# A change to a kernel

A Trainium2 kernel in raw Bass. Each change is traced through the code before it is run; then its result is given, and at the end why.

## The inputs

From the reference program:

~~~python
kernel_name = 'mk_decoder_preln_d2_seqx_r8_0bd736'
~~~

The reference program's inputs, by name, type and shape:

~~~text
x: float32 [16, 256, 128]
ctx_512: float32 [16, 64, 64]
L0_attn_in_proj_w: float32 [512, 128]
L0_attn_conv_w: float32 [256, 1, 4]
L0_attn_conv_b: float32 [256]
L0_attn_x_proj_w: float32 [40, 256]
L0_attn_dt_proj_w: float32 [256, 8]
L0_attn_dt_proj_b: float32 [256]
L0_attn_A_log: float32 [256, 16]
L0_attn_D: float32 [256]
L0_attn_out_proj_w: float32 [128, 256]
L0_attn_gate_w: float32 [8, 128]
L0_attn_w1: float32 [8, 512, 128]
L0_attn_w2: float32 [8, 128, 512]
L0_xattn_Wk: float32 [128, 128]
L0_xattn_bk: float32 [128]
L0_xattn_Wq: float32 [128, 128]
L0_xattn_bq: float32 [128]
L0_xattn_Wv: float32 [128, 128]
L0_xattn_bv: float32 [128]
L0_xattn_Wck: float32 [64, 128]
L0_xattn_bck: float32 [128]
L0_xattn_Wcq: float32 [128, 128]
L0_xattn_bcq: float32 [128]
L0_xattn_Wcv: float32 [64, 128]
L0_xattn_bcv: float32 [128]
L0_xattn_Wp: float32 [128, 128]
L0_xattn_bp: float32 [128]
L0_ffn_clip_x: float32 [1]
L0_ffn_clip_down: float32 [1]
L0_ffn_w_gate: float32 [352, 128]
L0_ffn_w_up: float32 [352, 128]
L0_ffn_w_down: float32 [128, 352]
L1_attn_w_in: float32 [128, 128]
L1_attn_w_out: float32 [128, 128]
L1_attn_w_gate: float32 [128, 128]
L1_attn_b_gate: float32 [128]
L1_attn_log_decay: float32 [64]
L1_attn_frequency: float32 [64]
L1_attn_coupling: float32 [4, 16, 16]
L1_attn_w_mlp1: float32 [512, 128]
L1_attn_b_mlp1: float32 [512]
L1_attn_w_mlp2: float32 [128, 512]
L1_attn_b_mlp2: float32 [128]
L1_attn_ln1_g: float32 [128]
L1_attn_ln1_b: float32 [128]
L1_attn_ln2_g: float32 [128]
L1_attn_ln2_b: float32 [128]
L1_xattn_ln1_g: float32 [128]
L1_xattn_ln1_b: float32 [128]
L1_xattn_ln2_g: float32 [128]
L1_xattn_ln2_b: float32 [128]
L1_xattn_a1_wq: float32 [16, 128, 32]
L1_xattn_a1_wk: float32 [16, 128, 32]
L1_xattn_a1_wv: float32 [16, 128, 32]
L1_xattn_a1_li1_w: float32 [512, 128]
L1_xattn_a1_li1_b: float32 [128]
L1_xattn_a1_lnx_g: float32 [128]
L1_xattn_a1_lnx_b: float32 [128]
L1_xattn_a1_lny_g: float32 [128]
L1_xattn_a1_lny_b: float32 [128]
L1_xattn_a1_ln3_g: float32 [128]
L1_xattn_a1_ln3_b: float32 [128]
L1_xattn_a1_li2_w: float32 [128, 512]
L1_xattn_a1_li2_b: float32 [512]
L1_xattn_a1_li3_w: float32 [512, 128]
L1_xattn_a1_li3_b: float32 [128]
L1_xattn_a2_wq: float32 [16, 128, 32]
L1_xattn_a2_wk: float32 [16, 64, 32]
L1_xattn_a2_wv: float32 [16, 64, 32]
L1_xattn_a2_li1_w: float32 [512, 128]
L1_xattn_a2_li1_b: float32 [128]
L1_xattn_a2_lnx_g: float32 [128]
L1_xattn_a2_lnx_b: float32 [128]
L1_xattn_a2_lny_g: float32 [64]
L1_xattn_a2_lny_b: float32 [64]
L1_xattn_a2_ln3_g: float32 [128]
L1_xattn_a2_ln3_b: float32 [128]
L1_xattn_a2_li2_w: float32 [128, 512]
L1_xattn_a2_li2_b: float32 [512]
L1_xattn_a2_li3_w: float32 [512, 128]
L1_xattn_a2_li3_b: float32 [128]
L1_ffn_Wr: float32 [8, 128]
L1_ffn_W1: float32 [8, 512, 128]
L1_ffn_W2: float32 [8, 128, 256]
~~~

## The kernel

This version passes the check below. Parts that the changes do not touch are left out, as marked.

~~~python
import itertools
import math
from contextlib import ExitStack
import concourse.bass as bass
from concourse import mybir
F32 = mybir.dt.float32
BF16 = mybir.dt.bfloat16
I32 = mybir.dt.int32
U32 = mybir.dt.uint32
ACT = mybir.ActivationFunctionType
ALU = mybir.AluOpType
AX_X = mybir.AxisListType.X
P = 128
NB, L = 16, 256
NT = NB * L // P
TB = L // P
C = 128
# ... lines 18 to 21 left out
def wait(eng, sem, value):
    if isinstance(value, int) and value <= 0:
        return
    eng.wait_ge(sem, value)
# ... lines 26 to 33 left out
class Steps:
# ... lines 35 to 38 left out
    def begin(self, turn):
        if isinstance(turn, int):
            if self.origin is None:
# ... lines 42 to 46 left out
        else:
            if self.origin is None:
# ... lines 49 to 73 left out
    def sb(self, name, shape, dt=F32):
        return self.ctx.enter_context(self.nc.sbuf_tensor(self.prefix + name, shape, dt))
# ... lines 76 to 153 left out
    def __init__(self, sc, ring=NT):
# ... lines 155 to 165 left out
def mamba(nc, xres, rt, ident, dram, mtag, store):
    NS, NP = 16, 8
    CH = 2 * NP
# ... lines 169 to 175 left out
    xs, _, filled = store
    first12, second, map_row, map_own, idx = rt.first, rt.second, rt.map_row, rt.map_own, rt.idx
    with ExitStack() as ctx:
        sc = Scope(nc, ctx, "s1_")
# ... lines 180 to 192 left out
        stat = sc.sb("stat", [P, NT, 8])
        var = sc.sb("var", [P, NT, 1])
        nmean = sc.sb("nmean", [P, NT])
# ... lines 196 to 202 stand in the diff
        xnT = sc.sb("xnT", [P, TAPS - 1 + L])
        u = [sc.sb(f"u{s}", [P, 2, L]) for s in range(2)]
        sres = [sc.sb(f"sres{s}", [P, TB, 256]) for s in range(2)]
# ... lines 206 to 228 left out
        before = sc.sb("before", [P, P])
# ... lines 230 to 263 left out
        turnP, outP = resP[:, 0, :], endsP[:, 1, :].rearrange("p (g c) -> p g c", g=TB)
        names = ("weights", "zeroed", "setup", "step", "h_ready", "xn_ready", "rr_ready", "turned",
                 "xnT_ready", "projected", "u_ready", "u_used", "sres_ready", "dbl_ready", "dt_copied", "bct_ready",
                 "pool_step", "pre_ready", "mag_ready", "em_ready", "lg_ready", "pos_ready",
                 "delta_ready", "du_ready", "du_turned", "duT_ready", "wb_ready", "wb_act", "wb_vec", "decayed", "fed", "scanned", "c_ready", "prodded",
                 "summed", "gated", "y_turned", "yT_ready",
                 "out_ready", "oss_ready", "orr_ready", "x2_ready", "kept", "means", "shifts", "grown", "taps", "skips",
                 "consts", "rturned", "rowT_ready", "logits", "lgs_ready", "doubled", "chosen", "split", "shared", "ranked", "slotted",
                 "run_ready", "counted", "route_step")
        S = {n: sc.sem(n) for n in names}
# ... lines 274 to 297 left out
        def _(pool):
# ... lines 299 to 306 left out
            def front(t):
                pool.wait_ge(S["means"], 2 if t == 0 else 4)
                wait(pool, S["xn_ready"], t)
                nc.gpsimd.tensor_tensor(norm.rstd[:], rows(var, t), norm.power[:], ALU.pow).then_inc(norm.rstd_ready, 1)
                pool.wait_ge(norm.rstd_ready, t + 1)
                rstd = norm.rstd[:, :, 0]
                nc.gpsimd.tensor_tensor(shift[:], cols(nmean, t), rstd, ALU.mult).then_inc(S["shifts"], 1)
                st.do(nc.gpsimd.tensor_tensor(ss[:], rows(stat, t)[:, :, 7], rstd, ALU.mult))
                st.do(nc.gpsimd.tensor_tensor(ss[:], ss[:], rstd, ALU.mult))
                st.done(nc.gpsimd.tensor_tensor(rr[:], ss[:], norm.power[:, :, 0], ALU.pow))
                st.hold(spare)
                nc.gpsimd.tensor_scalar(rr[:], rr[:], 1e12 * math.sqrt(C), None, ALU.min).then_inc(S["rr_ready"], 1)
            def weigh(t, s, p):
                if p == 0:
                    pool.wait_ge(S["duT_ready"], t + 1)
                    pool.wait_ge(S["bct_ready"], t + 1)
                wait(pool, S["fed"], CH * (t - 1) + 2 * p + 2)
                for n in (2 * p,):
                    ins = nc.gpsimd.tensor_tensor(wb[:, n, :, :], duT[:], bct[s][:, :, n:n + 1].to_broadcast([P, TB, 256]), ALU.mult)
                ins.then_inc(S["wb_ready"], 1)
# ... lines 327 to 332 left out
            def grow(t):
                pool.wait_ge(S["h_ready"], t + 1)
                nc.gpsimd.tensor_tensor(rows(xres, t), rows(xres, t), h[:], ALU.add).then_inc(S["grown"], 1)
# ... lines 336 to 347 left out
                st.hold(spare)
                nc.gpsimd.tensor_scalar(orr[:], orr[:], 1e12, math.sqrt(C), ALU.min, ALU.mult).then_inc(S["orr_ready"], 1)
            front(0)
# ... lines 351 to 356 stand in the diff
            pool.iota(first12[:, :, C], pattern=[[1, NT]], base=0, channel_multiplier=NT, **exact).then_inc(S["consts"], 1)
            pool.iota(turn_w[:], pattern=[[0, E], [XW, CAP // XW]], base=0, channel_multiplier=0, **exact).then_inc(S["consts"], 1)
            pool.iota(tile_no[:], pattern=[[1, J], [0, E]], base=0, channel_multiplier=0, **exact).then_inc(S["consts"], 1)
# ... lines 360 to 366 left out
            def sets(lump, lo, hi):
                if lump == 0 and lo == 0:
                    pool.wait_ge(filled, 32 * BLANKS)
                pool.wait_ge(S["doubled"], 2 * lump + 2)
                pool.wait_ge(S["shared"], 2 * lump + 2)
                pool.wait_ge(S["slotted"], lump + 1)
                for i in range(lump * T + lo, lump * T + hi):
                    rt.send(nc, xs, i)
            for t in range(NB):
                s = t % 2
# ... lines 377 to 396 stand in the diff
                if t == NB - 1:
                    sets(lot, 2, T)
                elif lot is not None and k < 2:
                    sets(lot, 3 * k + 2, 3 * k + 3)
            root_out(NB - 1)
        @block.scalar
        def _(ac):
            def norm_in(t):
                ac.wait_ge(S["shifts"], t + 1)
                wait(ac, S["grown"], t)
                for g in range(TB):
                    ins = nc.scalar.activation(h[:, g, :], row2(xres, t, g), ACT.Identity, bias=shift[:, g:g + 1],
                                               scale=norm.rstd[:, g, :])
                ins.then_inc(S["h_ready"], 1)
            def unit(t, s):
# ... lines 412 to 420 stand in the diff
                wait(ac, S["orr_ready"], t)
                for g in range(TB):
                    ins = nc.scalar.activation(osq[:, g, :], outP[:, g, :], ACT.Square, accum_out=oss[:, g:g + 1])
                ins.then_inc(S["oss_ready"], 1)
            def store(t):
                ac.wait_ge(S["orr_ready"], t + 1)
                if routed(t + 1) is not None:
                    ac.wait_ge(S["slotted"], routed(t + 1) + 1)
                for g in range(TB):
                    ins = nc.scalar.activation(row2(first12, t, g)[:, 0:C], outP[:, g, :], ACT.Copy, scale=orr[:, g:g + 1])
                ins.then_inc(S["x2_ready"], 1)
# ... lines 432 to 438 left out
            def shares(lump):
# ... lines 440 to 444 left out
                for k in range(2):
                    nc.scalar.activation(first12[:, lump * T:lump * T + T, C + 1] if k == 0 else second[:, :, C + 1], apart[:], ACT.Sigmoid, scale=1.0 - 2.0 * k
                                         ).then_inc(S["shared"], 1)
            def turn_in(t):
                ac.wait_ge(S["turned"], t + 1)
                wait(ac, S["projected"], 2 * t)
                nc.scalar.activation(xnT[:, TAPS - 1:], turnP, ACT.Copy).then_inc(S["xnT_ready"], 1)
            def front(t, s):
                ac.wait_ge(S["projected"], 2 * t + 1)
                wait(ac, S["u_used"], t - 1)
                for c in range(2):
                    ins = nc.scalar.activation(u[s][:, c, :], xmP[:, c, :], ACT.Silu, bias=convb[:, c:c + 1])
                ins.then_inc(S["u_ready"], 1)
                ac.wait_ge(S["projected"], 2 * t + 2)
                wait(ac, S["gated"], t - 1)
                nc.scalar.activation(sres[s][:], gresP, ACT.Silu).then_inc(S["sres_ready"], 1)
            def steps_out(t, s):
                ac.wait_ge(S["dbl_ready"], t + 1)
                nc.scalar.activation(dtT[:], dtP, ACT.Copy).then_inc(S["dt_copied"], 1)
                wait(ac, S["c_ready"], NP * (t - 1))
                wait(ac, S["wb_ready"], NP * (t - 1))
                wait(ac, S["wb_vec"], NP // 2 * (t - 1))
                nc.scalar.activation(bct[s][:], bctP, ACT.Copy).then_inc(S["bct_ready"], 1)
            def soft(t):
                ac.wait_ge(S["pre_ready"], t + 1)
                wait(ac, S["delta_ready"], t)
                wait(ac, S["pos_ready"], t)
                for c in range(2):
                    nc.scalar.activation(mag[:, c, :], xmP[:, c, :], ACT.Abs, bias=dtb[:, c:c + 1]
                                         ).then_inc(S["mag_ready"], 1)
                ac.wait_ge(S["mag_ready"], 4 * t + 2)
                nc.scalar.activation(em[:], mag[:], ACT.Exp, scale=-1.0).then_inc(S["em_ready"], 1)
                for c in range(2):
                    nc.scalar.activation(pos[:, c, :], xmP[:, c, :], ACT.Relu, bias=dtb[:, c:c + 1]
                                         ).then_inc(S["mag_ready"], 1)
# ... lines 480 to 482 left out
            def weigh(t, s, p):
                ac.wait_ge(S["duT_ready"], t + 1)
                ac.wait_ge(S["bct_ready"], t + 1)
                wait(ac, S["fed"], CH * (t - 1) + 2 * p + 2)
                n = 2 * p + 1
                for g in range(TB):
                    ins = nc.scalar.activation(wb[:, n, g, :], duT[:, g, :], ACT.Copy, scale=bct[s][:, g, n:n + 1])
                ins.then_inc(S["wb_act"], 1)
            def decays(t, p):
                if p == 0:
                    ac.wait_ge(S["delta_ready"], t + 1)
                    if t == 0:
                        ac.wait_ge(S["setup"], 2)
                        ac.wait_ge(S["zeroed"], 3)
                for c in range(2):
                    wait(ac, S["scanned"], CH * (t - 1) + 2 * p + c + 1)
                    for n in (2 * p, 2 * p + 1):
                        ins = nc.scalar.activation(decay[c][:, n, 1:], delta[:, c, 1:], ACT.Exp, scale=aneg[:, c, n:n + 1])
                    ins.then_inc(S["decayed"], 1)
            def duT_in(t):
                ac.wait_ge(S["du_turned"], t + 1)
                wait(ac, S["wb_ready"], NP * t)
                wait(ac, S["wb_vec"], NP // 2 * t)
                nc.scalar.activation(duT[:], duTP, ACT.Copy).then_inc(S["duT_ready"], 1)
            def yT_in(t):
                ac.wait_ge(S["y_turned"], t + 1)
                wait(ac, S["out_ready"], t)
                nc.scalar.activation(yT[:], yTP[:], ACT.Copy).then_inc(S["yT_ready"], 1)
            norm_in(0)
            unit(0, 0)
            turn_in(0)
            ac.wait_ge(S["weights"], LOADED)
            front(0, 0)
# ... lines 516 to 554 stand in the diff
                if more:
                    logarithm(t + 1)
                if t >= 2:
                    gates_in(t - 2)
                if routed(t) is not None:
                    shares(routed(t))
            yT_in(NB - 1)
            for t in (NB - 2, NB - 1):
                if t == NB - 1:
                    size_out(t)
                store(t)
# ... lines 566 to 569 left out
        def _(pe):
            pe.wait_ge(S["zeroed"], 3)
            def feed(t, s, k):
# ... lines 573 to 575 left out
                pe.wait_ge(S["wb_ready"], NP * t + p + 1)
                if p % 2 == 1:
                    pe.wait_ge(S["wb_vec"], NP // 2 * t + p // 2 + 1)
                else:
                    pe.wait_ge(S["wb_act"], NP // 2 * t + p // 2 + 1)
# ... lines 581 to 585 left out
            def spread(t, s, p):
                wait(pe, S["prodded"], 2 * (NP * t + p))
# ... lines 588 to 602 left out
            def sums(t, s, p, c):
                pe.wait_ge(S["prodded"], 2 * (NP * t + p) + c + 1)
                r = (NP * t + p) % RING
                for a in range(2):
                    for g in range(TB):
                        ins = nc.tensor.matmul(ysumP[:, g, c * P:(c + 1) * P], state[r][:, c, a, g * P:(g + 1) * P], ident[:],
                                               start=False, stop=(p == NP - 1 and a == 1), is_transpose=True, skip_group_check=True)
                ins.then_inc(S["summed"], 1)
            def turn_in(t, s):
                pe.wait_ge(S["xn_ready"], t + 1)
# ... lines 613 to 619 stand in the diff
                    pe.wait_ge(S["xnT_ready"], t + 1)
                    if t == 0:
                        pe.wait_ge(S["weights"], LOADED)
                        pe.wait_ge(S["taps"], 1)
                    wait(pe, S["duT_ready"], t)
                for k in range(TAPS):
                    ins = nc.tensor.matmul(xmP[:, c, :], wtap[:, k, c * P:(c + 1) * P], xnT[:, k:k + L],
                                           start=(k == 0), stop=(k == TAPS - 1))
                if c == 1:
# ... lines 629 to 635 stand in the diff
                ins.then_inc(S["projected"], 1)
            def dbl_out(t, s):
                pe.wait_ge(S["u_ready"], t + 1)
# ... lines 639 to 651 left out
            def turn_du(t):
                pe.wait_ge(S["mag_ready"], 4 * t + 4)
                pe.wait_ge(S["du_ready"], t + 1)
                for g in range(TB):
                    for c in range(2):
                        ins = nc.tensor.transpose(duTP[:, g, c * P:(c + 1) * P], du[:, c, g * P:(g + 1) * P], ident[:])
# ... lines 658 to 664 stand in the diff
                ins.then_inc(S["y_turned"], 1)
            def out(t):
                pe.wait_ge(S["yT_ready"], t + 1)
                for g in range(TB):
                    for c in range(2):
                        ins = nc.tensor.matmul(outP[:, g, :], yT[:, c, g * P:(g + 1) * P], wout[:, c, :],
# ... lines 671 to 695 left out
            def carry(t, s):
                wait(pe, S["x2_ready"], t)
                wait(pe, S["lgs_ready"], t if t == NB - 1 else t - 1)
# ... lines 699 to 705 stand in the diff
            conv_in(0, 0, 1)
# ... lines 707 to 712 stand in the diff
            feed(0, 0, 1)
            for t in range(NB):
                s = t % 2
                more = t < NB - 1
                for p in range(NP):
                    if p < NP - 1:
# ... lines 719 to 721 left out
                    elif t > 0:
                        sums(t - 1, 1 - s, NP - 1, 0)
# ... lines 724 to 726 left out
                    elif t > 0:
                        sums(t - 1, 1 - s, NP - 1, 1)
                    if p < NP - 1:
# ... lines 730 to 758 stand in the diff
                        if t >= 2:
                            gates(t - 2)
                        if more:
# ... lines 762 to 764 left out
            for c in range(2):
                sums(NB - 1, 1, NP - 1, c)
            turn_y(NB - 1, NB - 1)
# ... lines 768 to 777 left out
        def _(ve):
# ... lines 779 to 802 left out
            def scan(t, s, p, c):
                i = NP * t + p
# ... lines 805 to 810 left out
            def outputs(t, s, p, c):
                i = NP * t + p
# ... lines 813 to 816 left out
            def gate(t, s):
                ve.wait_ge(S["summed"], CH * (t + 1))
                ve.wait_ge(S["sres_ready"], t + 1)
# ... lines 820 to 851 left out
            def weigh(t, s, p):
                ve.wait_ge(S["duT_ready"], t + 1)
                ve.wait_ge(S["bct_ready"], t + 1)
                wait(ve, S["fed"], CH * (t - 1) + 2 * p + 2)
                n = 2 * p + 1
                for g in range(TB):
                    ins = nc.vector.tensor_scalar(wb[:, n, g, :], duT[:, g, :], bct[s][:, g, n:n + 1], None, ALU.mult)
                ins.then_inc(S["wb_vec"], 1)
            for t in range(NB):
                s = t % 2
                st.begin(t)
                weigh(t, s, 1)
                for p in range(NP):
# ... lines 865 to 870 left out
                    if p == 0 and routed(t) is not None:
                        choose(routed(t))
                    if p == 1 and t > 0 and routed(t - 1) is not None:
                        slots(routed(t - 1))
                    if p in (0, 2, 4):
                        weigh(t, s, p + 3)
# ... lines 877 to 900 left out
def mlp(nc, xres, ident, dram, tag, src, dst):
    G = 4
    N = NT // G
    W = G * P
    H = 4
    with ExitStack() as ctx:
        sc = Scope(nc, ctx, tag)
# ... lines 908 to 913 left out
        xn = [sc.sb(f"xn{s}", [P, G, C]) for s in range(2)]
# ... lines 915 to 917 left out
        turnP = sc.ps("turnP", [P, W])
        outP = [sc.ps(f"outP{s}", [P, G, C]) for s in range(2)]
        hidP = [sc.ps(f"hidP{s}", [P, W]) for s in range(4)]
        names = ("front_loaded", "loaded", "step", "tail_step", "xn_ready", "turned", "xT_ready", "hidden", "acted", "out", "out_used")
        S = {n: sc.sem(n) for n in names}
# ... lines 923 to 947 left out
        def _(ac):
            def turn_in(t, s):
                ac.wait_ge(S["turned"], t + 1)
                wait(ac, S["hidden"], (t - 1) * H)
                nc.scalar.activation(xT[s][:], turnP[:], ACT.Identity, scale=ln[:, 0:1], bias=ln[:, 1:2]
                                     ).then_inc(S["xT_ready"], 1)
            ac.wait_ge(S["front_loaded"], 32)
            turn_in(0, 0)
            ac.wait_ge(S["loaded"], 48)
            for t, s in groups(ac):
                if within(t, 1):
                    turn_in(t + 1, 1 - s)
# ... lines 960 to 964 left out
        def _(pe):
            pe.wait_ge(S["front_loaded"], 32)
            def turn(t, s):
                pe.wait_ge(S["xn_ready"], t + 1)
                wait(pe, S["xT_ready"], t)
                for g in range(G):
                    ins = nc.tensor.transpose(turnP[:, g * P:(g + 1) * P], xn[s][:, g, :], ident[:])
# ... lines 972 to 977 left out
            def out(t, s):
                wait(pe, S["out_used"], t - 1)
                pe.wait_ge(S["acted"], t * H + H)
                for g in range(G):
                    for c in range(H):
                        ins = nc.tensor.matmul(outP[s][:, g, :], act[s][:, c, g * P:g * P + P], w2[:, c, :], start=(c == 0),
# ... lines 984 to 995 left out
        def _(ve):
            st = Steps(ve, S["step"])
            def front(t, s):
                wait(ve, S["turned"], t - 1)
                norm.rows(nc, ve, st, t, lambda g: row(src, t, g), lambda g: xn[s][:, g, :])
                st.sync()
                nc.vector.tensor_copy(seen[:], xn[s][:, 0, 0:1]).then_inc(S["xn_ready"], 1)
# ... lines 1003 to 1006 left out
            def take(t, s):
                ve.wait_ge(S["out"], t + 1)
                st.sync()
                nc.vector.tensor_tensor(rows(dst, t), rows(dst, t), outP[s][:], ALU.add).then_inc(S["out_used"], 1)
            st.begin(0)
            front(0, 0)
            front(1, 1)
            ve.wait_ge(S["loaded"], 48)
            for t, s in groups(ve):
# ... lines 1016 to 1021 left out
                if within(t, 2):
                    front(t + 2, s)
            take(N - 1, (N - 1) % 2)
def mlp_route(nc, xres, ident, dram, tag, mtag, src, rt, store):
    G = 4
    N = NT // G
    W = G * P
# ... lines 1029 to 1033 left out
    xs, _, filled = store
    first, second, map_row, map_own, idx = rt.first, rt.second, rt.map_row, rt.map_own, rt.idx
    with ExitStack() as ctx:
        sc = Scope(nc, ctx, tag)
# ... lines 1038 to 1045 left out
        xn = [sc.sb(f"xn{s}", [P, G, C]) for s in range(2)]
# ... lines 1047 to 1052 left out
        before = sc.sb("before", [P, P])
# ... lines 1054 to 1074 left out
        turnP = sc.ps("turnP", [P, W])
        outP = [sc.ps(f"outP{s}", [P, G, C]) for s in range(2)]
# ... lines 1077 to 1080 left out
        S = {n: sc.sem(n) for n in names}
# ... lines 1082 to 1124 left out
        def _(ac):
            def turn_in(t):
                ac.wait_ge(S["turned"], t + 1)
                wait(ac, S["hidden"], (t - 1) * H)
                nc.scalar.activation(xT[t % 2][:], turnP[:], ACT.Identity, scale=ln[:, 0:1], bias=ln[:, 1:2]
                                     ).then_inc(S["xT_ready"], 1)
            ac.wait_ge(S["front_loaded"], 32)
            turn_in(0)
            ac.wait_ge(S["loaded"], 64)
            for t in range(N + 4):
# ... lines 1135 to 1139 left out
                if t + 1 < N:
                    turn_in(t + 1)
                if of(t, 2):
# ... lines 1143 to 1145 left out
                    nc.scalar.activation(rowT[r % 2][:].rearrange("p (g c) -> p g c", g=G), outP[r % 2][:], ACT.Copy
                                         ).then_inc(S["rowT_ready"], 1)
                    nc.scalar.activation(rows(second, r)[..., 0:C], rows(first, r)[..., 0:C], ACT.Copy).then_inc(S["doubled"], 1)
                if of(t, 4):
                    r = t - 4
                    ac.wait_ge(S["split"], r + 1)
                    for k in range(2):
                        nc.scalar.activation((first, second)[k][:, r * G:r * G + G, C + 1], apart[r % 2][:], ACT.Sigmoid, scale=1.0 - 2.0 * k
                                             ).then_inc(S["shared"], 1)
        @block.tensor
        def _(pe):
            pe.wait_ge(S["front_loaded"], 32)
            def turn(t):
                pe.wait_ge(S["xn_ready"], t + 1)
                wait(pe, S["xT_ready"], t)
                for g in range(G):
                    ins = nc.tensor.transpose(turnP[:, g * P:(g + 1) * P], xn[t % 2][:, g, :], ident[:])
# ... lines 1163 to 1168 left out
            def out(t):
# ... lines 1170 to 1172 left out
                for g in range(G):
                    for c in range(H):
                        ins = nc.tensor.matmul(outP[t % 2][:, g, :], act[t % 2][:, c, g * P:g * P + P], w2[:, c, :], start=(c == 0),
                                               stop=(c == H - 1))
                ins.then_inc(S["out"], 1)
            def rturn(r):
                pe.wait_ge(S["normed"], r + 1)
                for g in range(G):
                    ins = nc.tensor.transpose(outP[r % 2][:, g, :], first[:, r * G + g, 0:C], ident[:])
# ... lines 1182 to 1215 left out
        def _(ve):
# ... lines 1217 to 1220 left out
            def front(t):
                norm.scaled(nc, ve, st, t, lambda g: tile(src, t, g), lambda g: xn[t % 2][:, g, :])
                st.sync()
                nc.vector.tensor_copy(seen[:], xn[t % 2][:, 0, 0:1]).then_inc(S["xn_ready"], 1)
# ... lines 1225 to 1228 left out
            def take(t):
                ve.wait_ge(S["out"], t + 1)
                st.sync()
                nc.vector.tensor_tensor(rows(xres, t), rows(xres, t), outP[t % 2][:], ALU.add).then_inc(S["out_used"], 1)
# ... lines 1233 to 1257 left out
            for t in range(2):
                norm.stats(nc, ve, st, t, lambda g: tile(src, t, g))
                front(t)
# ... lines 1261 to 1263 left out
            for t in range(N + 4):
# ... lines 1265 to 1279 left out
                if t + 2 < N:
                    ve.wait_ge(S["turned"], t + 1)
                    front(t + 2)
# ... lines 1283 to 1300 left out
class Prepare:
    def __init__(self, nc, sc, src, hat, dst, affine, twice, add_to):
# ... lines 1303 to 1309 left out
        self.scale = [sc.sb(f"n_scale{k}", [P, TB]) for k in range(2)]
# ... lines 1311 to 1340 left out
    def roots(self, pool, st, b, k, free):
# ... lines 1342 to 1345 left out
        scale, shift = self.scale[k], self.shift[k]
        st.do(nc.gpsimd.tensor_tensor(self.vb[:], var, self.eps[:], ALU.add))
        if self.twice and k == 0:
# ... lines 1349 to 1353 left out
            st.do(nc.gpsimd.tensor_tensor(scale[:], self.ra[:], self.rb[:], ALU.mult))
        else:
            st.do(nc.gpsimd.tensor_tensor(scale[:], self.vb[:], self.half[:], ALU.pow))
        st.do(nc.gpsimd.tensor_tensor(shift[:], mean, scale[:], ALU.mult))
        nc.gpsimd.tensor_scalar(shift[:], shift[:], -1.0, None, ALU.mult).then_inc(self.factors[k], 1)
        pool.wait_ge(self.factors[k], b + 1)
    def scaled(self, ac, b, k, out, done):
# ... lines 1361 to 1363 left out
        for g in range(TB):
            ins = nc.scalar.activation(out(g), self.row(src, b, g), ACT.Identity, bias=self.shift[k][:, g:g + 1],
                                       scale=self.scale[k][:, g:g + 1])
# ... lines 1367 to 1369 left out
    def affinely(self, pool, st, b):
# ... lines 1371 to 1376 left out
        if self.add_to is not None:
            pool.wait_ge(self.affined, b + 1)
            st.do(nc.gpsimd.tensor_tensor(self.rows(self.add_to, b), self.rows(self.add_to, b), mine, ALU.add))
def attend_self(nc, ident, dram, tag, hat, base, dst, kind, D, ln, bias, src, affine=None, twice=False):
# ... lines 1381 to 1391 left out
    with ExitStack() as ctx:
        sc = Scope(nc, ctx, tag)
# ... lines 1394 to 1431 left out
        S = {n: sc.sem(n) for n in names}
# ... lines 1433 to 1541 left out
        def _(ac):
# ... lines 1543 to 1553 left out
            if bias:
                nc.scalar.activation(bqs[:], bq[:], ACT.Copy, scale=SCALE).then_inc(S["bias_ready"], 1)
                for i in range(2):
                    nc.scalar.activation(bvw[i][:], ident[:], ACT.Identity, scale=0.0, bias=bv[:, i:i + 1]
# ... lines 1558 to 1561 left out
            def take(n, b, s):
# ... lines 1563 to 1565 left out
                if n == "T":
                    wait(ac, made["K1"], b)
                    if ln:
                        nc.scalar.activation(xqT[:], itemP[:, 0:L], ACT.Identity, scale=lnw[:, 0:1], bias=lnw[:, 1:2])
                        ins = nc.scalar.activation(xkT[:], itemP[:, 0:L], ACT.Identity, scale=lnw[:, 2:3], bias=lnw[:, 3:4])
                    else:
                        ins = nc.scalar.activation(xqT[:], itemP[:, 0:L], ACT.Copy)
                elif n in ("Q0", "Q1"):
# ... lines 1574 to 1576 left out
                    if bias:
                        for c in range(2):
                            ins = nc.scalar.activation(q[:, i + c, :], itemP[:, c * L:c * L + L], ACT.Identity, scale=SCALE, bias=bqs[:, i + c:i + c + 1])
                    else:
                        ins = nc.scalar.activation(q[:, i:i + 2, :].rearrange("p c l -> p (c l)"), itemP[:], ACT.Copy, scale=SCALE)
                elif n in ("K0", "K1"):
# ... lines 1583 to 1590 left out
                elif WIDE:
# ... lines 1592 to 1611 left out
            def o_take(t, c):
# ... lines 1613 to 1616 left out
                elif c == 3:
# ... lines 1618 to 1639 left out
        def _(pe):
# ... lines 1641 to 1644 left out
            def make(n, b, s):
# ... lines 1646 to 1660 left out
                elif n in ("Q0", "Q1"):
                    for c in range(2):
                        ins = nc.tensor.matmul(itemP[:, c * L:c * L + L], wq[:, 2 * int(n[1]) + c, :], xqT[:], start=True, stop=True)
                elif n in ("K0", "K1"):
                    for c in range(2):
                        ins = nc.tensor.matmul(itemP[:, c * L:c * L + L], wk[:, 2 * int(n[1]) + c, :], xkT[:], start=True, stop=True)
                elif n in ("V0", "V1"):
# ... lines 1668 to 1670 left out
                elif n in ("R0", "R1"):
# ... lines 1672 to 1713 left out
            def pv(t, s, quad):
# ... lines 1715 to 1719 left out
                elif quad == 0:
# ... lines 1721 to 1836 left out
def attend_cross(nc, ident, dram, tag, hat, base, dst, D, ln, bias, ctx_ln, affine=None, add_to=None):
# ... lines 1838 to 1846 left out
    with ExitStack() as ctx:
        sc = Scope(nc, ctx, tag)
# ... lines 1849 to 1885 left out
        names = ["loaded", "biased", "sel_ready", "zeroed", "bias_ready", "cstep", "step", "pool_step", "staged", "scores", "maxed",
                 "subbed", "exped", "turned", "probT_ready", "pv", "densed", "o_out", "recip", "expanded", "yT_mm", "yT_ready",
# ... lines 1888 to 1891 left out
        S = {n: sc.sem(n) for n in names}
# ... lines 1893 to 1933 left out
        def _(pool):
# ... lines 1935 to 1963 left out
            pool.wait_ge(S["yT_ready"], 2)
# ... lines 1965 to 2000 left out
            for t, s in batches(pool):
                st.begin(t)
                more = not (known(t) and t + 2 >= NB)
                if not (known(t) and t == 0):
                    expand(t - 1)
                if affine and more:
# ... lines 2007 to 2009 left out
                if more:
# ... lines 2011 to 2015 left out
        def _(ac):
# ... lines 2017 to 2023 left out
            if bias:
                nc.scalar.activation(bqs[:], bq[:], ACT.Copy, scale=SCALE).then_inc(S["bias_ready"], 1)
                ac.wait_ge(S["bias_ready"], 1)
            ac.wait_ge(S["zeroed"], 2)
            for i, half in enumerate((itemA, itemB)):
                ac.wait_ge(S["yT_mm"], i + 1)
                kw = dict(scale=cln[:, 0:1], bias=cln[:, 1:2]) if ctx_ln else {}
                nc.scalar.activation(yT[:, 512 * i:512 * i + 512], half[0:64, :], ACT.Identity, **kw
                                     ).then_inc(S["yT_ready"], 1)
            def take(n, b, s):
# ... lines 2034 to 2036 left out
                if n == "T":
                    wait(ac, made[QL], b)
                    if ln:
                        ins = nc.scalar.activation(xqT[:], itemA[:, 0:L], ACT.Identity, scale=lnw[:, 0:1], bias=lnw[:, 1:2])
                    else:
                        ins = nc.scalar.activation(xqT[:], itemA[:, 0:L], ACT.Copy)
                elif n in ("Q0", "Q1"):
                    wait(ac, S["scores"], (b - 1) * U)
                    i = 2 * int(n[1])
                    if bias:
                        ins = nc.scalar.activation(q[s][:, 0, :], itemB[:, 0:L], ACT.Identity, scale=SCALE, bias=bqs[:, 0:1])
                    else:
                        ins = nc.scalar.activation(q[s][:, i:i + 2, :].rearrange("p c l -> p (c l)"), itemB[:], ACT.Copy, scale=SCALE)
                elif n == "K":
# ... lines 2051 to 2077 left out
            def o_take(t, s, u):
# ... lines 2079 to 2082 left out
                elif u == 3:
# ... lines 2084 to 2108 left out
        def _(pe):
# ... lines 2110 to 2116 left out
            pe.wait_ge(S["yT_ready"], 2)
            def make(n, b, s):
# ... lines 2119 to 2128 left out
                elif n in ("Q0", "Q1"):
                    for i, c in enumerate((2 * int(n[1]), 2 * int(n[1]) + 1) if WIDE else (0,)):
                        ins = nc.tensor.matmul(itemB[:, i * L:i * L + L], wq[:, c, :], xqT[:], start=True, stop=True)
                elif n == "K":
# ... lines 2133 to 2135 left out
                elif n == "V":
                    pe.wait_ge(S["y_ready"], b + 1)
                    ins = nc.tensor.matmul(itemA[:, 0:OC], y[s][:].rearrange("p a k -> p (a k)"), wv[:], start=True, stop=True)
                elif n in ("R0", "R1"):
# ... lines 2140 to 2169 left out
            def pv(t, s, u):
# ... lines 2171 to 2176 left out
                elif u == 0:
# ... lines 2178 to 2328 left out
def stage3(nc, xres, ident, dram, w):
# ... lines 2330 to 2336 left out
    W = G * P
# ... lines 2338 to 2344 left out
    with ExitStack() as ctx:
        sc = Scope(nc, ctx, "s3_")
# ... lines 2347 to 2368 left out
        xn = sc.sb("xn", [P, NT, C])
# ... lines 2370 to 2374 left out
        scale = sc.sb("scale", [P, 2])
# ... lines 2376 to 2386 left out
        turnP = [sc.ps(f"turnP{s}", [P, 2 * W], BF16) for s in range(2)]
        outP = [gateP[:, s, :] for s in range(2)]
# ... lines 2389 to 2391 left out
        S = {n: sc.sem(n) for n in names}
# ... lines 2393 to 2444 left out
        def _(ac):
            nc.scalar.activation(ident16[:], ident[:], ACT.Copy).then_inc(S["id16"], 1)
            for q in range(NQ):
                ac.wait_ge(S["shifts"], q + 1)
                for i in range(q * Q, q * Q + Q):
                    ins = nc.scalar.activation(xn[:, i, :], xres[:, i, :], ACT.Identity, bias=shift[:, i:i + 1],
                                               scale=rstd[:, i:i + 1])
# ... lines 2452 to 2457 left out
            nc.scalar.activation(wguT[:].rearrange("p a c f -> p (a c f)"), turnP[0][:, 0:2 * NC * P], ACT.Copy
                                 ).then_inc(S["wT"], 1)
            ac.wait_ge(S["w_turned"], 2)
            for c in range(NC):
                ins = nc.scalar.activation(wdT[0:MC[c], c, :], turnP[1][0:MC[c], c * P:(c + 1) * P], ACT.Copy)
# ... lines 2463 to 2465 left out
            def turn_in(t):
                ac.wait_ge(S["turned"], t + 1)
                nc.scalar.activation(cols(xqT[:], t), turnP[t % 2][:, 0:W], ACT.Copy).then_inc(S["xqT_ready"], 1)
            turn_in(0)
            for t in range(N):
                if t + 1 < N:
                    turn_in(t + 1)
                for c, m in enumerate(MC):
                    ac.wait_ge(S["gate"], t * NC + c + 1)
                    wait(ac, S["hid_ready"], (t - 1) * NC + c + 1)
                    nc.scalar.activation(silu[0:m, c, :], gateP[0:m, c, :], ACT.Silu, scale=guscale[0:m, c:c + 1]
# ... lines 2477 to 2486 left out
        def _(pe):
            pe.wait_ge(S["id16"], 1)
            pe.wait_ge(S["w_q"], 1)
            for a in range(2):
                for c in range(NC):
                    ins = nc.tensor.transpose(turnP[0][:, (a * NC + c) * P:(a * NC + c + 1) * P], wguq[:, a, c, :], ident16[:])
            ins.then_inc(S["w_turned"], 1)
            for c, m in enumerate(MC):
                ins = nc.tensor.transpose(turnP[1][0:m, c * P:(c + 1) * P], wdq[:, c * P:c * P + m], ident16[:])
# ... lines 2496 to 2499 left out
            def turn(t):
                pe.wait_ge(S["xq_ready"], t + 1)
                wait(pe, S["xqT_ready"], t - 1)
                for g in range(G):
                    ins = nc.tensor.transpose(turnP[t % 2][:, g * P:(g + 1) * P], xq[:, t * G + g, :], ident16[:])
# ... lines 2505 to 2518 left out
            for t in range(N):
# ... lines 2520 to 2522 left out
                for g in range(G):
                    for c, m in enumerate(MC):
                        ins = nc.tensor.matmul(outP[s][:, g * C:(g + 1) * C], hq[s][0:m, c, g * P:(g + 1) * P], wdT[0:m, c, :],
# ... lines 2526 to 2528 left out
        def _(ve):
# ... lines 2530 to 2600 left out
            for q in range(N // 2):
# ... lines 2602 to 2604 left out
                for t in (2 * q, 2 * q + 1):
                    nc.vector.tensor_scalar(rows(xq, t), rows(xn, t), -ROUND, None, ALU.add).then_inc(S["xq_ready"], 1)
# ... lines 2607 to 2659 left out
def stage4(nc, xres, ident, dram, waves):
# ... lines 2661 to 2663 left out
    W = G * P
# ... lines 2665 to 2669 left out
    with ExitStack() as ctx:
        sc = Scope(nc, ctx, "s4_")
# ... lines 2672 to 2696 left out
        xn = [sc.sb(f"xn{s}", [P, G, C]) for s in range(2)]
# ... lines 2698 to 2705 left out
        turnP = sc.ps("turnP", [P, W])
        hP = sc.ps("hP", [P, W])
        outP = sc.ps("outP", [P, W])
# ... lines 2709 to 2718 left out
        S = {n: sc.sem(n) for n in names}
# ... lines 2720 to 2775 left out
        def _(ac):
            ac.wait_ge(S["ln_loaded"], 16)
            def turn_in(t):
                ac.wait_ge(S["turned"], t + 1)
                wait(ac, S["gate_mm"], t - 1)
                nc.scalar.activation(xT[t % 2][:], turns_to[t % 2][:], ACT.Identity, scale=ln[:, 0:1], bias=ln[:, 1:2]
                                     ).then_inc(S["xT_ready"], 1)
# ... lines 2783 to 2792 left out
            nc.scalar.activation(weff[:], turnP[0:K, 0:2 * C].rearrange("k (a c) -> k a c", a=2), ACT.Copy).then_inc(S["weff_ready"], 1)
# ... lines 2794 to 2924 left out
        def _(ve):
# ... lines 2926 to 2938 left out
            def scaled(t):
# ... lines 2940 to 2946 left out
                nc.vector.tensor_copy(seen[:], xn[s][:, 0, 0:1]).then_inc(S["xn_ready"], 1)
            def kept(t):
# ... lines 2949 to 2964 left out
            def front(t):
                mine = rows(xres, t)
                ve.wait_ge(S["h_mm"], t + 1)
                rest.do(nc.vector.tensor_tensor(gh[:], tiled(hP), rows(gate, t), ALU.mult))
                nc.vector.tensor_tensor(x1[:], gh[:], rows(x0, t), ALU.add).then_inc(S["x1_ready"], 1)
                ve.wait_ge(S["x1_ready"], t + 1)
                stats(rest, 0, lambda g: x1[:, g, :], S["var2_ready"])
                rest.do(nc.vector.tensor_tensor(mine, mine, x1[:], ALU.add))
                rest.done(nc.vector.tensor_tensor(mine, mine, b2[:].unsqueeze(1).to_broadcast([P, G, C]), ALU.add))
            def scaled2(t):
# ... lines 2975 to 2980 left out
                nc.vector.tensor_copy(seen[:], xn[s][:, 0, 0:1]).then_inc(S["n2_ready"], 1)
            def take(t):
                ve.wait_ge(S["out"], t + 1)
                rest.sync()
                nc.vector.tensor_tensor(rows(xres, t), rows(xres, t), tiled(outP), ALU.add).then_inc(S["out_used"], 1)
# ... lines 2986 to 3025 left out
def sparse(nc, xres, ident, dram, tag, glu, store, src=None, rt=None, final=None):
# ... lines 3027 to 3033 left out
    W = R * P
# ... lines 3035 to 3037 left out
    with ExitStack() as ctx:
        sc = Scope(nc, ctx, tag)
# ... lines 3040 to 3048 left out
            before = sc.sb("before", [P, P])
# ... lines 3050 to 3086 left out
        turnP = [sc.ps(f"turnP{s}", [P, G * P]) for s in range(2)]
# ... lines 3088 to 3093 left out
        S = {n: sc.sem(n) for n in names}
# ... lines 3095 to 3187 left out
        def _(ve):
            st = Steps(ve, S["step"])
            def front(t):
                if src is None:
                    norm.rows(nc, ve, st, t, lambda g: rows(xres, t, g), lambda g: rows(row[:, 0], t, g)[..., 0:C])
                else:
                    for g in range(G):
                        st.done(nc.vector.tensor_copy(rows(row[:, 0], t, g)[..., 0:C], rows(src, t, g)))
                st.sync()
                nc.vector.tensor_copy(count[:, 0:1], ends[:, 0:1]).then_inc(S["normed"], 1)
# ... lines 3198 to 3252 left out
            def turn_in(j, s, q):
                ve.wait_ge(S["xT_turned"], j + 1)
                wait(ve, S["hidden"], j - 1)
                nc.vector.tensor_copy(xT[s % 2][:], turnP[s % 2][:, 0:W]).then_inc(S["xT_ready"], 1)
# ... lines 3257 to 3262 left out
            def scale(j, s, q):
# ... lines 3264 to 3301 left out
        def _(ac):
            for j in turns(ac, 0 if rt else N // 2):
                for s in range(2):
# ... lines 3305 to 3307 left out
                    nc.scalar.activation(xnT[s][:], turnP[s][:], ACT.Copy).then_inc(S["xnT_ready"], 1)
# ... lines 3309 to 3327 left out
        def route(pe):
            pe.wait_ge(S["weights"], 16)
            for t in range(N):
                s = t % 2
                pe.wait_ge(S["normed"], t + 1)
                wait(pe, S["xnT_ready"], t - 1)
# ... lines 3334 to 3336 left out
                pe.wait_ge(S["xnT_ready"], t + 1)
# ... lines 3338 to 3381 left out
        sc = Scope(nc, ctx, "s5_")
# ... lines 3383 to 3414 left out
        sc = Scope(nc, ctx, "")
        xres = sc.sb("xres", [P, NT, C])
        ident = sc.sb("ident", [P, P])
# ... lines 3418 to 3455 left out
~~~

## The check

Each version is built for the chip and then run in the instruction-level simulator with its race detector on. The run must end, and the outputs must be finite and agree with the reference within bounds. A version can fail by a data race, a semaphore race, a deadlock, NaN or inf, wrong values, a read of memory that it has not written, or a refusal by the build. The simulator fills memory that was never written with NaN and refuses most reads of bytes that still belong to an earlier tile.

## Change 1, to the kernel above

~~~diff
--- before.py
+++ after.py
@@ -196,7 +196,7 @@
         dd = sc.sb("dd", [P, 2, P])
         cell = sc.sb("cell", [P, 2])
         h = sc.sb("h", [P, TB, C])
-        xn = [sc.sb(f"xn{r}", [P, TB, C]) for r in range(3)]
+        xn = [sc.sb(f"xn{r}", [P, TB, C]) for r in range(4)]
         shift = sc.sb("shift", [P, TB])
         ss = sc.sb("ss", [P, TB])
         rr = sc.sb("rr", [P, TB])
@@ -351,6 +351,7 @@
             grow(0)
             front(1)
             lost_part(0)
+            grow(1)
             steps_in(0, 0)
             exact = dict(allow_small_or_imprecise_dtypes=True)
             pool.iota(col[:], pattern=[[0, T], [1, E]], base=0, channel_multiplier=0, **exact).then_inc(S["consts"], 1)
@@ -377,20 +378,19 @@
                 more = t < NB - 1
                 st.begin(t)
                 lot, k = ((t - 7) // 4, (t - 7) % 4) if t >= 7 else (None, 0)
-                for p in range(4):
-                    weigh(t, s, p)
-                if more:
-                    grow(t + 1)
-                for p in range(4, 6):
-                    weigh(t, s, p)
-                if lot is not None and k < 3:
-                    sets(lot, 3 * k, 3 * k + 2)
-                for p in range(6, NP):
+                for p in range(3):
                     weigh(t, s, p)
                 if t + 2 < NB:
                     front(t + 2)
+                for p in range(3, NP):
+                    weigh(t, s, p)
                 if more:
                     lost_part(t + 1)
+                if t + 2 < NB:
+                    grow(t + 2)
+                if lot is not None and k < 3:
+                    sets(lot, 3 * k, 3 * k + 2)
+                if more:
                     steps_in(t + 1, 1 - s)
                 if t > 0:
                     root_out(t - 1)
@@ -412,9 +412,9 @@
                 ac.wait_ge(S["rr_ready"], t + 1)
                 ac.wait_ge(S["h_ready"], t + 1)
                 wait(ac, S["turned"], t - 1)
-                wait(ac, S["kept"], t - 2)
+                wait(ac, S["kept"], t - 3)
                 for g in range(TB):
-                    ins = nc.scalar.activation(xn[t % 3][:, g, :], h[:, g, :], ACT.Copy, scale=rr[:, g:g + 1])
+                    ins = nc.scalar.activation(xn[t % 4][:, g, :], h[:, g, :], ACT.Copy, scale=rr[:, g:g + 1])
                 ins.then_inc(S["xn_ready"], 1)
             def size_out(t):
                 ac.wait_ge(S["out_ready"], t + 1)
@@ -516,39 +516,42 @@
             nc.scalar.activation(aneg[:], alog[:], ACT.Exp).then_inc(S["setup"], 1)
             steps_out(0, 0)
             soft(0)
+            norm_in(1)
+            unit(1, 1)
             logarithm(0)
+            turn_in(1)
             for t in range(NB):
                 s = t % 2
                 more = t < NB - 1
                 decays(t, 0)
                 duT_in(t)
                 weigh(t, s, 0)
-                if more:
-                    norm_in(t + 1)
                 decays(t, 1)
-                if more:
-                    unit(t + 1, 1 - s)
                 weigh(t, s, 2)
                 decays(t, 2)
                 if more:
-                    turn_in(t + 1)
+                    front(t + 1, 1 - s)
                 decays(t, 3)
                 weigh(t, s, 4)
+                if more:
+                    steps_out(t + 1, 1 - s)
+                decays(t, 4)
+                weigh(t, s, 6)
+                if more:
+                    soft(t + 1)
                 if t >= 2:
                     store(t - 2)
                 if t >= 1:
                     yT_in(t - 1)
-                decays(t, 4)
-                weigh(t, s, 6)
                 decays(t, 5)
-                if more:
-                    front(t + 1, 1 - s)
-                    steps_out(t + 1, 1 - s)
+                if t + 2 < NB:
+                    norm_in(t + 2)
+                    unit(t + 2, s)
                 decays(t, 6)
                 if t >= 1:
                     size_out(t - 1)
-                if more:
-                    soft(t + 1)
+                if t + 2 < NB:
+                    turn_in(t + 2)
                 decays(t, 7)
                 if t >= 2:
                     rows_in(t - 2)
@@ -613,7 +616,7 @@
                 wait(pe, S["yT_ready"], t - 2)
                 wait(pe, S["sres_ready"], t)
                 for g in range(TB):
-                    ins = nc.tensor.transpose(turnP[:, g * P:(g + 1) * P], xn[t % 3][:, g, :], ident[:])
+                    ins = nc.tensor.transpose(turnP[:, g * P:(g + 1) * P], xn[t % 4][:, g, :], ident[:])
                 ins.then_inc(S["turned"], 1)
             def conv_in(t, s, c):
                 if c == 0:
@@ -629,7 +632,7 @@
                     ins.then_inc(S["projected"], 1)
             def res_in(t, s):
                 pe.wait_ge(S["xnT_ready"], t + 1)
-                wait(pe, S["yT_ready"], t - 1)
+                wait(pe, S["yT_ready"], t - 2)
                 for g in range(TB):
                     ins = nc.tensor.matmul(gresP[:, g, :], xnT[:, TAPS - 1 + g * P:TAPS - 1 + (g + 1) * P], win[:, 256:512],
                                            start=True, stop=True)
@@ -658,7 +661,7 @@
                 ins.then_inc(S["du_turned"], 1)
             def turn_y(t, above):
                 pe.wait_ge(S["gated"], t + 1)
-                pe.wait_ge(S["xnT_ready"], above + 1)
+                pe.wait_ge(S["sres_ready"], above + 1)
                 for c in range(2):
                     for g in range(TB):
                         ins = nc.tensor.transpose(yTP[:, c, g * P:(g + 1) * P], yg[:, g, c * P:(c + 1) * P], ident[:])
@@ -699,7 +702,7 @@
                 if routed(t) is not None:
                     pe.wait_ge(S["slotted"], routed(t) + 1)
                 for g in range(TB):
-                    ins = nc.tensor.matmul(outP[:, g, :], ident[:], xn[t % 3][:, g, :], start=(g == 0), stop=False)
+                    ins = nc.tensor.matmul(outP[:, g, :], ident[:], xn[t % 4][:, g, :], start=(g == 0), stop=False)
                 ins.then_inc(S["kept"], 1)
             turn_in(0, 0)
             conv_in(0, 0, 0)
@@ -707,6 +710,7 @@
             res_in(0, 0)
             dbl_out(0, 0)
             pre_out(0, 0)
+            turn_in(1, 1)
             turn_du(0)
             pe.wait_ge(S["skips"], 1)
             feed(0, 0, 0)
@@ -730,29 +734,30 @@
                         feed(t, s, 2 * p + 3)
                     if p == 0:
                         if more:
-                            turn_in(t + 1, 1 - s)
+                            conv_in(t + 1, 1 - s, 0)
                         skip(t, s)
                         if t > 0 and routed(t - 1) is not None:
                             ranks(routed(t - 1))
                     elif p == 1:
                         if more:
-                            conv_in(t + 1, 1 - s, 0)
-                        if t > 0:
-                            turn_y(t - 1, min(t + 1, NB - 1))
+                            conv_in(t + 1, 1 - s, 1)
                     elif p == 2:
-                        if more:
-                            conv_in(t + 1, 1 - s, 1)
-                    elif p == 3:
                         if more:
                             res_in(t + 1, 1 - s)
                             dbl_out(t + 1, 1 - s)
-                    elif p == 4:
+                    elif p == 3:
                         if more:
                             pre_out(t + 1, 1 - s)
+                        if t > 0:
+                            turn_y(t - 1, min(t + 1, NB - 1))
+                    elif p == 4:
                         if t > 0:
                             carry(t - 1, 1 - s)
                             out(t - 1)
                     elif p == 5:
+                        if t + 2 < NB:
+                            turn_in(t + 2, s)
+                    elif p == 6:
                         if t >= 2:
                             turn_rows(t - 2)
                     elif p == 7:
~~~

### Trace

1. The hunks in order.
- `xn` goes from 3 to 4 buffers of `[P, TB, C]`.
- Pool prologue: `grow(1)` is added before `steps_in(0, 0)`.
- Pool loop: `front(t + 2)` moves after weigh 2. `grow(t + 2)` and `sets` move after all weighs and `lost_part`.
- `unit`: `kept` wait becomes t-3, index becomes `t % 4`.
- ACT: `norm_in/unit/turn_in` run one batch further ahead. `front`, `steps_out`, `soft` for t+1 come earlier; `store` and `yT_in` come after them.
- PE `turn_in` and `carry`: index `t % 4`.
- `res_in`: `yT_ready` wait t-1 becomes t-2.
- `turn_y`: waits `sres_ready` instead of `xnT_ready`.
- PE prologue gains `turn_in(1, 1)`. PE loop: conv at p0/p1, res and dbl at p2, pre and turn_y at p3, carry/out at p4, `turn_in(t + 2)` at p5, `turn_rows` at p6.

2. `xn` ring. Batch t reuses the buffer of t-4. `carry(j)` raises `kept` to j+1, so `wait(ac, S["kept"], t - 3)` means carry(t-4) is complete. For t=4 it waits 1, carry(0). Unit(4) runs in iteration 2 and carry(0) is in PE iteration 1 at p4. For t=15 it waits 12, carry(11), in PE iteration 12, while unit(15) runs in iteration 13. All readers (`turn_in`, `carry`) and the writer use `% 4`. The transpose of t-4 precedes its carry on PE, and matmuls complete in program order on TensorE according to the Trainium skill's TensorE page. The ring is consistent. Growth is 2·128·4 = 1024 bytes per partition; the total cannot be formed.

3. `h`, `rstd`, `shift`, `rr`. `norm_in(t+2)` waits `shifts` t+3 and `grown` t+2. Grow(t+1) is issued in Pool iteration t-1, or as the prologue's grow(1) for t=0. The next `h` write therefore follows the Pool read of `h`. `front(t+2)` waits `xn_ready` t+2, from unit(t+1), so `rstd`, `shift` and `rr` are no longer being read. Grow counts: prologue 0 and 1, loop 2 to 15, sixteen in all. Each `grow(t)` waits `h_ready` t+1, after `norm_in(t)` has read `xres`.

4. Prologue: can grow(1) block? It waits `h_ready` 2. ACT reaches `norm_in(1)` after `soft(0)`, which needs `pre_ready` 1 and zero values of `delta_ready` and `pos_ready`, hence nothing from `steps_in(0, 0)`. `shifts` 2 comes from front(1), earlier on Pool, and `grown` 1 from grow(0). PE `turn_in(1, 1)` waits `xn_ready` 2 and `sres_ready` 1, both free of `du_ready`. ACT `turn_in(1)` needs `turned` 2 and `projected` 2, met by the first conv and res. PE `turn_du(0)` then gets `du_ready` after Pool passes grow(1). No circle on the printed lines.

5. The `resP` bank. `turnP` is `resP[:, 0, :]`; the old waits show that `gresP` and `yTP` share its storage. In iteration t the sequence is now res_in(t+1), turn_y(t-1), turn_in(t+2).
- res_in(t+1) follows the ACT read of turnP(t+1), since it waits `xnT_ready` t+2. It must also follow the read of yTP(t-2), which is `yT_ready` t-1, and the new wait is (t+1)-2 = t-1.
- turn_y(t-1, t+1) waits `sres_ready` t+2, so ACT has read gresP(t+1).
- turn_in(t+2) waits `yT_ready` t, the read of yTP(t-1), and `sres_ready` t+2.
At t=0, turn_in(2) waits `sres_ready` 2, and conv_in(1) already waited for the read of turnP(1). At t=15, `above` is 15 and `sres_ready` 16 exists. The final turn_y(15) comes after out(14), which waited `yT_ready` 15. Every handover in this bank has a completion wait.

6. `xnT` is single. ACT `turn_in(t+2)` waits `projected` 2t+4. Each batch gives two increments, one at conv c=1 and one at res_in, so both readers of batch t+1 are finished. In iteration t these are at p1 and p2. The write of `xnT` is ordered.

7. `xmP` and `duTP`. conv_in(t+1, c=0) at p0 waits `duT_ready` t+1. ACT issues `duT_in(t)` after decays 0; its inputs are turn_du(t), ahead of it on PE, and the weighs of t-1. Soft's reads of `xmP` are closed earlier by turn_du's `mag_ready` wait. The data PSUM behind `dbl_out` is in left-out lines; the printed order res, dbl, pre is retained and `u_ready` guards it.

8. ACT against PE inside iteration t: does early `front(t+1)` deadlock? It waits `projected` 2t+4 from PE p2, after decays 2 and weigh 2 are issued. PE feeds pair p+1 in trip p: at p=1 pair 2 needs ACT weigh 2, already issued; at p=2 pair 3 needs the vector weigh issued in vector trip p=0. Pool weigh 3 lies behind front(t+2), which needs only `xn_ready` t+2 from the prior iteration. `front` also waits `gated` t, i.e. gate(t-1). In the earlier version PE stopped at p1 in turn_y for that same event, having fed only through pair 2, so gate(t-1) cannot require scan 3. Decays 2 suffices.

9. Continuing: `steps_out(t+1)` needs dbl_out at p2. `soft(t+1)` needs pre_out at PE p3, and PE before p3's block needs pair 4, whose ACT weigh 4 and decays 3 are already issued. turn_y at p3 needs `sres_ready` t+2, produced already. `store(t-2)` needs `orr_ready` t-1 from Pool's root_out in iteration t-1. `yT_in(t-1)` needs turn_y at p3. carry(t-1) at p4 needs `x2_ready` t-1 from that store. At p5 PE waits `xn_ready` t+3 after ACT issued decays 5 and weigh 6; unit(t+2) waits `kept` t-1, carry(t-2), an iteration back. `size_out(t-1)` needs out at p4. The chain always points to earlier items.

10. Other double buffers. `front(t+1)` overwrites `u` of t-1 behind `u_used` t, and `sres` behind `gated` t. `steps_out(t+1)` waits `c_ready`, `wb_ready` and `wb_vec` for all of t-1. `em`, `mag`, `pos` are behind `delta_ready` and `pos_ready` t+1, from steps_in(t) and lost_part(t), which precede any Pool work of iteration t. `lost_part(t+1)` still follows soft and precedes steps_in.

11. Routing. At t=7 `sets(0, 0, 2)` waits `slotted` 1 from vector trip p=1, and no grow now lies behind it: `grow(t + 2)` comes first. carry and store keep their `slotted` waits. `turn_rows` moves from p5 to p6, still after out and before gates; its own waits are left out, but `rows_in(t-2)` follows decays 7, so p6 is reachable.

12. The riskiest new accesses are the reorderings in `resP`. They are closed by `sres_ready` above+1, `yT_ready` t-2 in res_in, and `yT_ready` t-2 with `sres_ready` t in turn_in. No printed line gives a race or cycle. Residual doubt sits in unseen waits of dbl_out, pre_out, turn_rows and the vector loop. The forecast is a pass.

Verdict before the run: it passes the check (chance of passing: 84 in 100).

### Result

The version passed the check. It also gave the right result on a Trainium2 chip.

## Why change 1 passed

A near version deadlocked:

~~~text
DeadlockException: Deadlock detected!
simulate(): machine quiescent with 30 timeline(s) still parked — deadlock:
  Core 0: ACT waits for PE, PE waits for ACT.
  Core 0: ACT is stuck at I-1509 (EventSemaphore, just before kernel.py:423): s1_out_ready (Sem147) is 1 and must be >= 2. PE I-3942 (Matmult, kernel.py:673) would add 1, but comes 5 instructions after I-3936, where PE is stuck; 14 more instructions would add to it.
  Core 0: PE is stuck at I-3936 (Matmult, kernel.py:705): s1_x2_ready (Sem150) is 0 and must be >= 1. ACT I-1517 (Activation, kernel.py:430) would add 1, but comes 6 instructions after I-1509, where ACT is stuck; 15 more instructions would add to it.
[cut]
~~~

From that version to this one:

~~~diff
--- before.py
+++ after.py
@@ -540,4 +540,6 @@
                 if more:
                     soft(t + 1)
+                if t >= 2:
+                    store(t - 2)
                 if t >= 1:
                     yT_in(t - 1)
@@ -551,6 +553,4 @@
                 if t + 2 < NB:
                     turn_in(t + 2)
-                if t >= 2:
-                    store(t - 2)
                 decays(t, 7)
                 if t >= 2:
~~~

The two versions differ in the loop of ACT and PE through `outP`. On ACT in iteration t, `store(t - 2)` raises `x2_ready` to t-1. On PE, `carry(t - 1, 1 - s)` waits for that value through `wait(pe, S["x2_ready"], t)`, and `out(t - 1)` comes after it. Only then does `out_ready` reach t, for which ACT's `size_out(t - 1)` waits. So ACT must issue `store(t - 2)` before `size_out(t - 1)`. The passing version does so: the store follows `soft(t + 1)`, ahead of `yT_in(t - 1)`, and `size_out` follows `decays(t, 6)`.

The near version puts the store after `size_out` and `turn_in`. At t = 2 ACT stands in `size_out(1)`: `s1_out_ready` is 1 and must be 2. PE stands in `carry(1)`, at I-3936: `s1_x2_ready` is 0 and must be 1. The increment from `store(0)`, I-1517, lies behind ACT's stuck I-1509, and that of `out(1)`, I-3942, lies behind PE's I-3936. Each engine's missing increment is behind its own wait.

The rule comes from the code's waits and from the message: an increment that a peer needs must not be queued behind a wait that the peer can satisfy only after it has received that increment. The `resP` handovers hold by `xnT_ready`, `sres_ready` and `yT_ready`, as the printed waits show.

The trace in hindsight. The forecast was right. Step 9 decided it: it took `store(t-2)` before `carry(t-1)` ("needs `x2_ready` t-1 from that store") and `size_out(t-1)` after `out`. It gave both links, though it did not say that swapping store and `size_out` closes a cycle. Step 5 closes the PSUM bank handovers with counts that hold.



Steps 7, 10 and 11 rest partly on left-out lines of `dbl_out`, `steps_in` and `turn_rows`. Step 8 infers what `gate(t-1)` can need from where PE stopped in the earlier version, since the scan and gate scheduling is left out. The simulator result settles those doubts for the simulator, and the chip run gave the right result.

To carry over. When a software-pipelined loop is reordered across engines, check for each moved call that its increment is issued before any wait on the same queue that the peer can satisfy only after receiving it; here that means `store(t - 2)` before `size_out(t - 1)`.
